# A change to a kernel

A Trainium2 kernel in Tile for eight cores. Each change is traced through the code before it is run; then its result is given, and at the end why.

## The inputs

From the reference program:

~~~python
kernel_name = 'mk_early_fusion_d1_tok_img1024_r4_6d58b0'
~~~

The reference program's inputs, by name, type and shape, before any split over the cores:

~~~text
x: bfloat16 [64, 3, 96, 96]
txt: bfloat16 [64, 32, 256]
L0_tok_W: bfloat16 [256, 768]
L0_tok_b: bfloat16 [256]
L0_tok_cls_token: bfloat16 [1, 1, 256]
L0_tok_pos_embedding: bfloat16 [1, 37, 256]
L0_attn_Wqkv: bfloat16 [256, 768]
L0_attn_bqkv: bfloat16 [768]
L0_attn_Wout: bfloat16 [256, 256]
L0_attn_bout: bfloat16 [256]
L0_ffn_wg: bfloat16 [256, 8]
L0_ffn_w1: bfloat16 [8, 256, 1024]
L0_ffn_b1: bfloat16 [8, 1024]
L0_ffn_w2: bfloat16 [8, 1024, 256]
L0_ffn_b2: bfloat16 [8, 256]
~~~

## The kernel

This version passes the check below. Lines that stand in the diff are not repeated here, as marked.

~~~python
import concourse.bass as bass
import concourse.tile as tile
from concourse import mybir
from concourse.libnrt import TRN2_NUM_CORES_PER_NODE, PhysicalAddress, get_dma_mask_from_physical, logical_to_physical_core_id
from concourse.masks import make_identity
from concourse.kernels.custom_comms.mesh import tile_mesh_allgather_device
F32 = mybir.dt.float32
BF = mybir.dt.bfloat16
U32 = mybir.dt.uint32
ALU = mybir.AluOpType
ACTF = mybir.ActivationFunctionType
AX = mybir.AxisListType
NT = 552
NTP = 640
E = 8
C = 192
CH = 96
CAP = 1104.0
GROUPS = [list(range(8))]
NP = [128, 128, 108, 108, 80]
def local_to_global():
    t = [[b * 69 + 37 + n for b in range(4 * i, 4 * i + 4) for n in range(32)] for i in range(2)]
    t += [[b * 69 + 1 + n for b in bs for n in range(36)] for bs in ((0, 1, 2), (3, 4, 5), (6, 7))]
    t[4] += [b * 69 for b in range(8)]
    return t
def input_shard_spec():
    s = (("core_a", "core_b", "hbm"), None, None)
    return {"x": s + (None,), "txt": s}
def kernel(tc, ins, outs):
    nc = tc.nc
    out = outs[0]
    x, txt = ins["x"], ins["txt"]
    pid = nc.vector.partition_id()
    nc.scalar.preload_act_table_set("natural_log_exp_and_others")
    with tc.sbuf_pool(name="const", bufs=1) as cp, tc.sbuf_pool(name="sb", bufs=1) as sb, \
            tc.tile_pool(name="dr", bufs=1, space=bass.MemoryType.DRAM) as dr, \
            tc.sbuf_pool(name="pP", bufs=2) as pPool:
        ea_cm = tc.sbuf_pool(name="ea", bufs=1)
        ea = ea_cm.__enter__()
        xs = [ea.tile([96, 768], BF, name=f"xs{c}") for c in range(3)]
# ... lines 41 to 61 stand in the diff
        nc.sync.dma_start(out=Wout[:], in_=ins["L0_attn_Wout"].rearrange("(c p) e -> p c e", p=128))
        wg = sb.tile([128, 2, 8], BF, name="wg")
        nc.sync.dma_start(out=wg[:], in_=ins["L0_ffn_wg"].rearrange("(c p) e -> p c e", p=128))
        b2 = sb.tile([8, 256], BF, name="b2")
        nc.sync.dma_start(out=b2[:], in_=ins["L0_ffn_b2"][:, :])
        w1 = [sb.tile([128, 2, 1024], BF, name=f"w1_{e}") for e in range(E)]
        w2 = [sb.tile([128, 8, 256], BF, name=f"w2_{e}") for e in range(E)]
        for e in range(E):
            nc.sync.dma_start(out=w1[e][:], in_=ins["L0_ffn_w1"][e].rearrange("(c p) h -> p c h", p=128))
# ... lines 71 to 79 stand in the diff
        eps = cp.tile([128, 1], F32, name="eps")
        nc.vector.memset(eps[:], 1e-5)
        S = ea.tile([39, 3, 128], BF, name="S")
        nc.gpsimd.memset(S[:], 0.0)
        def pick(ap, pattern, base):
            nc.gpsimd.affine_select(out=ap, in_=ap, pattern=pattern, compare_op=ALU.not_equal, fill=1.0, base=base,
                                    channel_multiplier=1)
        for j, nb in enumerate((3, 3, 2)):
            sv = S[:, j, 0:36 * nb].rearrange("k (b n) -> k b n", b=nb)
            pick(sv, [[0, nb], [-1, 36]], -1)
# ... lines 90 to 95 stand in the diff
            nc.gpsimd.iota(ap, pattern=pattern, base=base, channel_multiplier=0, allow_small_or_imprecise_dtypes=True)
        iota(origr[:, 0:2, :].rearrange("p t (b n) -> p (t b) n", b=4), [[69, 8], [1, 32]], 37)
        for j, nb in enumerate((3, 3, 2)):
            iota(origr[:, 2 + j, 0:36 * nb].rearrange("p (b n) -> p b n", b=nb), [[69, nb], [1, 36]], 1 + 207 * j)
# ... lines 100 to 117 stand in the diff
        iota8 = cp.tile([128, 8], F32, name="iota8")
        iota(iota8[:], [[1, 8]], 0)
        iotap = cp.tile([128, 2], F32, name="iotap")
        nc.gpsimd.iota(iotap[:], pattern=[[CH, 2]], base=0, channel_multiplier=1, allow_small_or_imprecise_dtypes=True)
        rmask = cp.tile([128, 8, 8], F32, name="rmask")
        nc.gpsimd.memset(rmask[:], 1.0)
        nc.gpsimd.affine_select(out=rmask[:], in_=rmask[:], pattern=[[1, 8], [-1, 8]], compare_op=ALU.is_gt,
# ... lines 125 to 137 stand in the diff
        VT = sb.tile([128, 2, 33], F32, name="VT")
        wgf = sb.tile([128, 2, 8], F32, name="wgf")
        xnT = ea.tile([128, 2, NTP], BF, name="xnT")
        hres = ea.tile([128, 5, 256], F32, name="hres")
        kvw = ea.tile([128, 5, 256], BF, name="kvw")
        kn = sb.tile([128, 5], F32, name="kn")
        selrk = sb.tile([128, 5, 8], BF, name="selrk")
        qb = ea.tile([128, 2, NTP], BF, name="qb")
        sqq = ea.tile([128, 2, NTP], BF, name="sqq")
        qk = ea.tile([128, 2, NTP], BF, name="qk")
        nc.vector.memset(qk[:, :, 256:NTP], 0.0)
        h2 = ea.tile([128, 5, 256], F32, name="h2")
        h2b = sb.tile([128, 5, 256], BF, name="h2b")
        h2T = ea.tile([128, 5, 2, 128], F32, name="h2T")
        tm = sb.tile([128, 5, 256], BF, name="tm")
        with tc.psum_pool(name="ps", bufs=8) as pp, tc.sbuf_pool(name="wk", bufs=3) as wk:
            def ps(shape, dt, nm):
                return pp.tile(shape, dt, name=nm, tag="ps")
            def rsqrt(out_, in_, bias=None):
                nc.scalar.activation(out=out_, in_=in_, func=ACTF.Ln, **({} if bias is None else {"bias": bias}))
                nc.scalar.activation(out=out_, in_=out_, func=ACTF.Exp, scale=-0.5)
            def stats(src):
                st = wk.tile([128, 6], F32, name="st")
                nc.vector.bn_stats(out=st[:], in_=src)
                mv = wk.tile([128, 2], F32, name="mv")
                nc.vector.bn_aggr(out=mv[:], in_=st[:])
# ... lines 164 to 197 stand in the diff
                        nc.tensor.matmul(qps[:], lhsT=Wqkv[:, c, m * 128:m * 128 + 128], rhs=xnT[:, c, t0:t1],
# ... lines 199 to 219 stand in the diff
                for s in range(2):
# ... lines 221 to 273 stand in the diff
            mv2 = sb.tile([128, 5, 2], F32, name="mv2")
            lg = sb.tile([128, 5, 8], F32, name="lg")
            nc.vector.tensor_copy(out=lg[:], in_=lps[:])
            mx = sb.tile([128, 5, 8], F32, name="mx")
            ix = sb.tile([128, 5, 8], U32, name="ix")
            for i in range(5):
                nc.vector.max(out=mx[:, i, :], in_=lg[:, i, :])
                nc.vector.max_index(out=ix[:, i, :], in_max=mx[:, i, :], in_values=lg[:, i, :])
            ixf = sb.tile([128, 5, 2], F32, name="ixf")
            nc.vector.tensor_copy(out=ixf[:], in_=ix[:, :, 0:2])
            M = sb.tile([128, 5, 2, 8], BF, name="M")
            for k in range(2):
                nc.vector.tensor_tensor(out=M[:, :, k, :], in0=iota8[:].unsqueeze(1).to_broadcast([128, 5, 8]),
                                        in1=ixf[:, :, k:k + 1].to_broadcast([128, 5, 8]), op=ALU.is_equal)
            Ms = sb.tile([128, 5, 8], BF, name="Ms")
            nc.vector.tensor_tensor(out=Ms[:], in0=M[:, :, 0], in1=M[:, :, 1], op=ALU.add)
            rps = ps([128, 5, 8], F32, "rps")
            for i in range(5):
# ... lines 292 to 298 stand in the diff
            nc.vector.tensor_tensor(out=sp[:], in0=rps[:], in1=big[:], op=ALU.add)
            def build_P(e):
                P = pPool.tile([128, 5, C], BF, name="P")
                for i in range(5):
                    nc.vector.tensor_scalar(out=P[:, i, :], in0=iotaC[:], scalar1=sp[:, i, e:e + 1], scalar2=None, op0=ALU.is_equal)
                return P
            for i in range(5):
                st = wk.tile([128, 6], F32, name="st")
                nc.vector.bn_stats(out=st[:], in_=h2[:, i])
                nc.vector.bn_aggr(out=mv2[:, i], in_=st[:])
            rsqrt(rs2[:], mv2[:, :, 1], eps[:])
            nm = sb.tile([128, 5], F32, name="nm")
            nc.vector.scalar_tensor_tensor(out=nm[:], in0=mv2[:, :, 0], scalar=-1.0, in1=rs2[:], op0=ALU.mult, op1=ALU.mult)
            for i in range(5):
# ... lines 313 to 339 stand in the diff
                                     start=False, stop=(i == 4), skip_group_check=True)
            rank = sb.tile([128, 6, 2, 8], F32, name="rank")
            nc.vector.tensor_copy(out=rank[:].rearrange("p i k e -> p i (k e)"), in_=kps[:])
            every = sb.tile([1, 8, 16], F32, name="every")
            mine = sb.tile([1, 16], F32, name="mine")
            nc.vector.tensor_copy(out=mine[:], in_=rank[0:1, 5].rearrange("p k e -> p (k e)"))
            tile_mesh_allgather_device(tc, every[:], mine[:], "R p f -> S p R f", replica_groups=GROUPS)
            mymask = cp.tile([128, 8], F32, name="mymask")
            nc.vector.tensor_copy(out=mymask[:], in_=rmask[:].rearrange("p q r -> p (q r)")[:, bass.ds(pid * 8, 8)])
            onesf = cp.tile([1, 128], F32, name="onesf")
            nc.vector.memset(onesf[:], 1.0)
            dl = sb.tile([128, 5, 8], F32, name="dl")
            nc.vector.tensor_tensor(out=dl[:], in0=mx[:], in1=mx[:, :, 0:1].to_broadcast([128, 5, 8]), op=ALU.subtract)
            nc.vector.tensor_tensor(out=dl[:], in0=dl[:], in1=rs2[:].unsqueeze(2).to_broadcast([128, 5, 8]), op=ALU.mult)
            ex = sb.tile([128, 5, 8], F32, name="ex")
            nc.scalar.activation(out=ex[:], in_=dl[:], func=ACTF.Exp)
            z = sb.tile([128, 5], F32, name="z")
            nc.vector.tensor_reduce(out=z[:], in_=ex[:], axis=AX.X, op=ALU.add)
            s2 = sb.tile([128, 5], F32, name="s2")
            nc.vector.tensor_reduce(out=s2[:], in_=ex[:, :, 0:2], axis=AX.X, op=ALU.add)
            nc.vector.scalar_tensor_tensor(out=s2[:], in0=z[:], scalar=1e-9, in1=s2[:], op0=ALU.mult, op1=ALU.max)
# ... lines 361 to 367 stand in the diff
            evm = sb.tile([128, 8, 16], F32, name="evm")
            nc.vector.tensor_tensor(out=evm[:], in0=ev[:], in1=mymask[:].unsqueeze(2).to_broadcast([128, 8, 16]), op=ALU.mult)
            base = sb.tile([128, 2, 8], F32, name="base")
            nc.vector.tensor_reduce(out=base[:].rearrange("p k e -> p (k e)"), in_=evm[:].rearrange("p r f -> p f r"), axis=AX.X, op=ALU.add)
            t1 = sb.tile([128, 8], F32, name="t1")
            nc.vector.tensor_reduce(out=t1[:], in_=ev[:, :, 0:8].rearrange("p r f -> p f r"), axis=AX.X, op=ALU.add)
            nc.vector.tensor_tensor(out=base[:, 1], in0=base[:, 1], in1=t1[:], op=ALU.add)
            gk = sb.tile([128, 5, 2, 8], F32, name="gk")
            for k in range(2):
                nc.vector.tensor_tensor(out=gk[:, :, k], in0=rank[:, 0:5, k],
                                        in1=base[:, k:k + 1].to_broadcast([128, 5, 8]), op=ALU.add)
                nc.vector.scalar_tensor_tensor(out=gk[:, :, k], in0=gk[:, :, k], scalar=CAP, in1=M[:, 0:5, k], op0=ALU.is_lt, op1=ALU.mult)
                nc.vector.tensor_tensor(out=gk[:, :, k], in0=gk[:, :, k],
                                        in1=gv[:, :, k:k + 1].to_broadcast([128, 5, 8]), op=ALU.mult)
# ... lines 382 to 437 stand in the diff
                                 skip_group_check=True)
                nc.vector.tensor_copy(out=ob[:, i, :], in_=acc[:, i, :])
            allo = fin.tile([128, 8, 1280], BF, name="allo")
            nc.gpsimd.memset(allo[:], 0.0)
            flat = ob[:].rearrange("p i d -> p (i d)")
            with tc.collective(replica_groups=GROUPS, shared_outs=[allo[:]], sems=8) as cc:
                for arm in tc.SwitchCoreId([mybir.EngineType.Pool], n=TRN2_NUM_CORES_PER_NODE):
                    r = arm.logical % 8
                    dst = logical_to_physical_core_id(arm.logical - r)
                    if r:
                        pa = PhysicalAddress.from_phys(dst)
                        cc.remote_dma(allo[:, r, :], flat, remote_sem=cc.sems[r], pid=pa.pnc, routing_id=pa.rid,
                                      dma_engine_mask=get_dma_mask_from_physical(arm.pa.phys, dst))
                    else:
                        cc.wait_entry_barrier(synchronizes=[allo[:]])
                        for s in range(1, 8):
                            m = get_dma_mask_from_physical(logical_to_physical_core_id(arm.logical + s), dst)
                            cc.wait_inc(cc.sems[s], bin(m).count("1"), acquire=[allo[:, s, :]])
            of = out.rearrange("b t d -> (b t) d")
            for r in range(8):
                eng = nc.sync if r % 2 == 0 else nc.scalar
                av = allo[:, r, :].rearrange("p (i d) -> p i d", i=5) if r else ob
                eng.dma_start(out=of[r * NT:r * NT + 512].rearrange("(i p) d -> p i d", p=128), in_=av[:, 0:4, :])
                eng.dma_start(out=of[r * NT + 512:r * NT + NT], in_=av[0:40, 4, :])
~~~

## The check

Each version is built for the chip and then run in the instruction-level simulator with its race detector on. The run must end, and the outputs must be finite and agree with the reference within bounds. A version can fail by a data race, a semaphore race, a deadlock, NaN or inf, wrong values, a read of memory that it has not written, or a refusal by the build. The simulator fills memory that was never written with NaN and refuses most reads of bytes that still belong to an earlier tile. Tile gives a tile its slot at its first write; tiles of one tag take their slots in the order in which the code first writes them, while other ready work may be reordered; a deadlock over slots is found when the kernel is built.

## Change 1, to the kernel above

~~~diff
--- before.py
+++ after.py
@@ -41,21 +41,21 @@
         for c, eng in enumerate((nc.sync, nc.scalar, nc.sync)):
             eng.dma_start(out=xs[c][:], in_=x[:, c].rearrange("b (r s) w -> b r (s w)", s=8))
         T = ea.tile([128, 2, 256], BF, name="T")
-        nc.scalar.dma_start(out=T[:], in_=txt.rearrange("(t b) n d -> (b n) t d", t=2))
         Wn = ea.tile([128, 2, 768], BF, name="Wn")
-        nc.sync.dma_start(out=Wn[:], in_=ins["L0_tok_W"].rearrange("(h p) d -> p h d", p=128))
+        nc.scalar.dma_start(out=Wn[:], in_=ins["L0_tok_W"].rearrange("(h p) d -> p h d", p=128))
+        nc.sync.dma_start(out=T[:], in_=txt.rearrange("(t b) n d -> (b n) t d", t=2))
+        V = ea.tile([39, 256], BF, name="V")
+        nc.scalar.dma_start(out=V[0:37], in_=ins["L0_tok_pos_embedding"][0])
+        nc.gpsimd.dma_start(out=V[37:38], in_=ins["L0_tok_cls_token"][0])
+        nc.gpsimd.dma_start(out=V[38:39], in_=ins["L0_tok_b"].rearrange("(o d) -> o d", o=1))
         Wqkv = ea.tile([128, 2, 768], BF, name="Wqkv")
-        nc.scalar.dma_start(out=Wqkv[:], in_=ins["L0_attn_Wqkv"].rearrange("(c p) e -> p c e", p=128))
+        nc.sync.dma_start(out=Wqkv[:], in_=ins["L0_attn_Wqkv"].rearrange("(c p) e -> p c e", p=128))
         bqkv = ins["L0_attn_bqkv"].rearrange("(o d) -> o d", o=1)
         bkv = ea.tile([1, 512], BF, name="bkv")
         nc.sync.dma_start(out=bkv[:], in_=bqkv[:, 256:768])
-        V = ea.tile([39, 256], BF, name="V")
-        nc.sync.dma_start(out=V[0:37], in_=ins["L0_tok_pos_embedding"][0])
-        nc.scalar.dma_start(out=V[37:38], in_=ins["L0_tok_cls_token"][0])
-        nc.sync.dma_start(out=V[38:39], in_=ins["L0_tok_b"].rearrange("(o d) -> o d", o=1))
         Vb = ea.tile([33, 256], BF, name="Vb")
+        nc.gpsimd.dma_start(out=Vb[32:33], in_=bqkv[:, 0:256])
         nc.sync.dma_start(out=Vb[0:32], in_=ins["L0_ffn_b1"].rearrange("e (j d) -> (e j) d", j=4))
-        nc.sync.dma_start(out=Vb[32:33], in_=bqkv[:, 0:256])
         boutB = ea.tile([128, 256], BF, name="boutB")
         nc.sync.dma_start(out=boutB[:], in_=ins["L0_attn_bout"][:].partition_broadcast(128))
         Wout = ea.tile([128, 2, 256], BF, name="Wout")
@@ -71,9 +71,7 @@
             nc.sync.dma_start(out=w2[e][:], in_=ins["L0_ffn_w2"][e].rearrange("(c p) d -> p c d", p=128))
         ident = cp.tile([128, 128], BF, name="ident")
         make_identity(nc, ident[:])
-        identf = cp.tile([128, 128], F32, name="identf")
-        nc.vector.tensor_copy(out=identf[:], in_=ident[:])
-        ones = cp.tile([128, 128], BF, name="ones")
+        ones = cp.tile([128, 512], BF, name="ones")
         nc.vector.memset(ones[:], 1.0)
         avgf = cp.tile([128, 128], F32, name="avgf")
         nc.vector.memset(avgf[:], 1.0 / 256)
@@ -90,6 +88,8 @@
             pick(sv, [[0, nb], [0, 36]], -38)
         pick(S[:, 2, 72:80], [[0, 8]], 0)
         pick(S[:, 2, 72:80], [[0, 8]], -37)
+        identf = cp.tile([128, 128], F32, name="identf")
+        nc.gpsimd.tensor_copy(out=identf[:], in_=ident[:])
         origr = ea.tile([128, 5, 128], F32, name="origr")
         nc.vector.memset(origr[:], 2000.0)
         def iota(ap, pattern, base):
@@ -100,18 +100,10 @@
         iota(origr[:, 4, 72:80], [[69, 8]], 0)
         otmp = ea.tile([128, 5, 128], F32, name="otmp")
         nc.gpsimd.tensor_tensor(out=otmp[:], in0=origr[:], in1=identf[:].unsqueeze(1).to_broadcast([128, 5, 128]), op=ALU.mult)
-        origc = cp.tile([128, 5], F32, name="origc")
-        nc.vector.tensor_reduce(out=origc[:], in_=otmp[:], axis=AX.X, op=ALU.add)
         iota69 = cp.tile([128, 8], F32, name="iota69")
         iota(iota69[:], [[69, 8]], 0)
-        sel = cp.tile([128, 5, 8], F32, name="sel")
-        sel2 = cp.tile([128, 5, 8], F32, name="sel2")
-        nc.vector.tensor_tensor(out=sel[:], in0=origc[:].unsqueeze(2).to_broadcast([128, 5, 8]),
-                                in1=iota69[:].unsqueeze(1).to_broadcast([128, 5, 8]), op=ALU.subtract)
-        nc.vector.tensor_scalar(out=sel2[:], in0=sel[:], scalar1=69.0, scalar2=None, op0=ALU.is_lt)
-        nc.vector.scalar_tensor_tensor(out=sel[:], in0=sel[:], scalar=0.0, in1=sel2[:], op0=ALU.is_ge, op1=ALU.mult)
         U = cp.tile([128, 128], BF, name="U")
-        nc.gpsimd.affine_select(out=U[:], in_=ones[:], pattern=[[1, 128]], compare_op=ALU.is_gt, fill=0.0,
+        nc.gpsimd.affine_select(out=U[:], in_=ones[:, 0:128], pattern=[[1, 128]], compare_op=ALU.is_gt, fill=0.0,
                                 base=0, channel_multiplier=-1)
         iotaC = cp.tile([128, C], BF, name="iotaC")
         iota(iotaC[:], [[1, C]], 0)
@@ -125,13 +117,22 @@
                                 fill=0.0, base=0, channel_multiplier=0)
         iotaN = ea.tile([128, NTP], F32, name="iotaN")
         iota(iotaN[:], [[1, NTP]], 0)
+        origc = cp.tile([128, 5], F32, name="origc")
         Perm = cp.tile([128, 5, NTP], BF, name="Perm")
-        L = ea.tile([128, 5, NTP], BF, name="L")
-        for i in range(5):
-            nc.gpsimd.tensor_scalar(out=Perm[:, i], in0=iotaN[:], scalar1=origc[:, i:i + 1], scalar2=None, op0=ALU.is_equal)
-        for i in range(5):
-            nc.gpsimd.tensor_scalar(out=L[:, i], in0=origr[:].rearrange("p j q -> p (j q)"), scalar1=origc[:, i:i + 1],
-                                    scalar2=None, op0=ALU.is_gt)
+        L = cp.tile([128, 5, NTP], BF, name="L")
+        sel = cp.tile([128, 5, 8], F32, name="sel")
+        sel2 = cp.tile([128, 5, 8], F32, name="sel2")
+        def order_consts():
+            nc.vector.tensor_reduce(out=origc[:], in_=otmp[:], axis=AX.X, op=ALU.add)
+            nc.vector.tensor_tensor(out=sel[:], in0=origc[:].unsqueeze(2).to_broadcast([128, 5, 8]),
+                                    in1=iota69[:].unsqueeze(1).to_broadcast([128, 5, 8]), op=ALU.subtract)
+            nc.vector.tensor_scalar(out=sel2[:], in0=sel[:], scalar1=69.0, scalar2=None, op0=ALU.is_lt)
+            nc.vector.scalar_tensor_tensor(out=sel[:], in0=sel[:], scalar=0.0, in1=sel2[:], op0=ALU.is_ge, op1=ALU.mult)
+            for i in range(5):
+                nc.gpsimd.tensor_scalar(out=Perm[:, i], in0=iotaN[:], scalar1=origc[:, i:i + 1], scalar2=None, op0=ALU.is_equal)
+            for i in range(5):
+                nc.gpsimd.tensor_scalar(out=L[:, i], in0=origr[:].rearrange("p j q -> p (j q)"), scalar1=origc[:, i:i + 1],
+                                        scalar2=None, op0=ALU.is_gt)
         xq = ea.tile([96, 3, 6, 8, 16], BF, name="xq")
         xT = ea.tile([128, 3, 2, 288], BF, name="xT")
         Wt = ea.tile([128, 6, 256], BF, name="Wt")
@@ -164,34 +165,35 @@
                 rs = wk.tile([128, 1], F32, name="rs")
                 rsqrt(rs[:], mv[:, 1:2], eps[:])
                 return mv, rs
-            kvT = ps([128, 2, 8], F32, "kvT")
-            qnp = ps([128, 5], F32, "qnp")
+            warm = ps([128, 512], F32, "warm")
+            for _ in range(7):
+                nc.tensor.matmul(warm[:], lhsT=ones[:, 0:128], rhs=ones[:], start=True, stop=True)
             def ln_tile(i, src):
                 mv, rs = stats(src)
                 xn = wk.tile([128, 256], BF, name="xn")
                 nc.vector.tensor_scalar(out=xn[:], in0=src, scalar1=mv[:, 0:1], scalar2=rs[:], op0=ALU.subtract, op1=ALU.mult)
+                return xn
+            def ln_transpose(i, xn):
                 tps = ps([128, 2, 128], BF, "tps")
                 for c in range(2):
                     nc.tensor.transpose(tps[:, c, :], xn[:, c * 128:c * 128 + 128], ident[:])
                 nc.scalar.copy(out=xnT[:, :, i * 128:i * 128 + 128], in_=tps[:])
+            def residual(i, src):
                 nc.vector.tensor_tensor(out=hres[:, i], in0=src, in1=boutB[:], op=ALU.add)
-            def kv_tile(i):
+            def kv_mm(i):
                 kvp = ps([128, 512], F32, "kvp")
-                nc.tensor.matmul(kvp[:], lhsT=ones[0:1, :], rhs=bkv[:], start=True, stop=False)
+                nc.tensor.matmul(kvp[:], lhsT=ones[0:1, 0:128], rhs=bkv[:], start=True, stop=False)
                 for c in range(2):
                     nc.tensor.matmul(kvp[:], lhsT=xnT[:, c, i * 128:i * 128 + 128], rhs=Wqkv[:, c, 256:768],
                                      start=False, stop=(c == 1))
-                junk = wk.tile([128, 256], BF, name="junk")
-                nc.scalar.activation(out=junk[:], in_=kvp[:, 0:256], func=ACTF.Square, accum_out=kn[:, i:i + 1])
                 ks = wk.tile([128, 256], BF, name="ks")
                 nc.scalar.copy(out=ks[:], in_=kvp[:, 0:256])
                 nc.vector.tensor_tensor(out=kvw[:, i], in0=ks[:], in1=kvp[:, 256:512], op=ALU.mult)
+                junk = wk.tile([128, 256], BF, name="junk")
+                nc.scalar.activation(out=junk[:], in_=kvp[:, 0:256], func=ACTF.Square, accum_out=kn[:, i:i + 1])
                 rsqrt(kn[:, i:i + 1], kn[:, i:i + 1])
                 nc.vector.tensor_scalar(out=selrk[:, i], in0=sel[:, i], scalar1=kn[:, i:i + 1], scalar2=None, op0=ALU.mult)
-                for c in range(2):
-                    nc.tensor.matmul(kvT[:, c, :], lhsT=kvw[0:NP[i], i, c * 128:c * 128 + 128], rhs=selrk[0:NP[i], i],
-                                     start=(i == 0 and c == 0), stop=(i == 4), skip_group_check=True)
-            def q_cols(t0, t1):
+            def q_mm(t0, t1):
                 for m in range(2):
                     qps = ps([128, t1 - t0], F32, "qps")
                     for c in range(2):
@@ -199,21 +201,9 @@
                                          start=(c == 0), stop=(c == 1))
                     nc.vector.tensor_scalar(out=qb[:, m, t0:t1], in0=qps[:], scalar1=VT[:, m, 32:33], scalar2=None, op0=ALU.add)
                     nc.scalar.activation(out=sqq[:, m, t0:t1], in_=qps[:], func=ACTF.Square, bias=VT[:, m, 32:33])
-                for i in range(t0 // 128, t1 // 128):
-                    for c in range(2):
-                        nc.tensor.matmul(qnp[:, i:i + 1], lhsT=sqq[:, c, i * 128:i * 128 + 128], rhs=ones[:, 0:1],
-                                         start=(i == 0 and c == 0), stop=(c == 1), skip_group_check=True)
-            for i in range(2):
-                ln_tile(i, T[:, i, :])
-            for c in range(3):
-                v = xs[c][:].rearrange("r (s w q) -> r w s q", s=8, w=6)
-                (nc.scalar.copy if c == 1 else nc.vector.tensor_copy)(out=xq[:, c], in_=v)
-            for c in range(2):
-                wps = ps([128, 6, 128], BF, "wps")
-                for q in range(6):
-                    nc.tensor.transpose(wps[:, q, :], Wn[:, c, q * 128:q * 128 + 128], ident[:])
-                nc.scalar.copy(out=Wt[:, :, c * 128:c * 128 + 128], in_=wps[:])
-            for c in range(3):
+            def permute(c, eng):
+                eng(out=xq[:, c], in_=xs[c][:].rearrange("r (s w q) -> r w s q", s=8, w=6))
+            def x_transpose(c):
                 xps = ps([128, 6, 96], BF, "xps")
                 for w in range(6):
                     nc.tensor.transpose(xps[:, w, :], xq[:, c, w].rearrange("r s q -> r (s q)"), ident[0:96, 0:96])
@@ -221,53 +211,101 @@
                     o = xT[:, c, s, :].rearrange("p (r w) -> p r w", w=6)
                     v = xps[:].rearrange("p w (r s) -> p s r w", s=2)[:, s]
                     (nc.vector.tensor_copy if s == 0 else nc.scalar.copy)(out=o, in_=v)
+            def w_transpose(c):
+                wps = ps([128, 6, 128], BF, "wps")
+                for q in range(6):
+                    nc.tensor.transpose(wps[:, q, :], Wn[:, c, q * 128:q * 128 + 128], ident[:])
+                nc.scalar.copy(out=Wt[:, 0:3, c * 128:c * 128 + 128], in_=wps[:, 0:3])
+                nc.vector.tensor_copy(out=Wt[:, 3:6, c * 128:c * 128 + 128], in_=wps[:, 3:6])
+            hsrc = {0: T[:, 0, :], 1: T[:, 1, :]}
+            def patches(j):
+                n = (108, 108, 72)[j]
+                hps = ps([128, 256], F32, "hps")
+                for q in range(6):
+                    nc.tensor.matmul(hps[0:n], lhsT=xT[:, q // 2, q % 2, 108 * j:108 * j + n], rhs=Wt[:, q, :],
+                                     start=(q == 0), stop=False, skip_group_check=True)
+                nc.tensor.matmul(hps[:], lhsT=S[:, j, :], rhs=V[:], start=False, stop=True, skip_group_check=True)
+                hsrc[2 + j] = hps[:]
+            permute(0, nc.vector.tensor_copy)
+            permute(1, nc.scalar.copy)
+            permute(2, nc.vector.tensor_copy)
+            x_transpose(0)
+            x_transpose(1)
+            x_transpose(2)
+            xn = {}
+            w_transpose(0)
+            w_transpose(1)
+            for i in range(2):
+                xn[i] = ln_tile(i, hsrc[i])
+            patches(0)
+            ln_transpose(0, xn[0])
+            ln_transpose(1, xn[1])
+            xn[2] = ln_tile(2, hsrc[2])
+            patches(1)
+            xn[3] = ln_tile(3, hsrc[3])
+            patches(2)
+            xn[4] = ln_tile(4, hsrc[4])
+            order_consts()
             vps = ps([128, 2, 34], BF, "vps")
             for c in range(2):
                 nc.tensor.transpose(vps[:, c, 0:33], Vb[:, c * 128:c * 128 + 128], ident[0:33, 0:33])
             nc.vector.tensor_copy(out=VT[:], in_=vps[:, :, 0:33])
-            for j, n in enumerate((108, 108, 72)):
-                hps = ps([128, 256], F32, "hps")
-                nc.tensor.matmul(hps[:], lhsT=S[:, j, :], rhs=V[:], start=True, stop=False, skip_group_check=True)
-                for q in range(6):
-                    nc.tensor.matmul(hps[0:n], lhsT=xT[:, q // 2, q % 2, 108 * j:108 * j + n], rhs=Wt[:, q, :],
-                                     start=False, stop=(q == 5), skip_group_check=True)
-                ln_tile(2 + j, hps[:])
-                if j == 0:
-                    for i in range(2):
-                        kv_tile(i)
-                    q_cols(0, 256)
-            nc.vector.tensor_copy(out=wgf[:], in_=wg[:])
-            gps = ps([128, 8], F32, "gps")
+            kv_mm(0)
+            ln_transpose(2, xn[2])
+            residual(2, hsrc[2])
+            kv_mm(1)
+            ln_transpose(3, xn[3])
+            residual(3, hsrc[3])
+            kv_mm(2)
+            ln_transpose(4, xn[4])
+            residual(4, hsrc[4])
+            kv_mm(3)
+            kv_mm(4)
+            q_mm(0, 256)
+            q_mm(256, 640)
+            kvT = ps([128, 2, 8], F32, "kvT")
             for c in range(2):
-                nc.tensor.matmul(gps[:], lhsT=avgf[:], rhs=wgf[:, c], start=(c == 0), stop=(c == 1))
-            nc.vector.tensor_tensor(out=wgf[:], in0=wgf[:], in1=gps[:].unsqueeze(1).to_broadcast([128, 2, 8]), op=ALU.subtract)
-            for i in range(2, 5):
-                kv_tile(i)
-            q_cols(256, 640)
-            rq = sb.tile([128, 5], F32, name="rq")
-            rsqrt(rq[:], qnp[:])
+                for i in range(5):
+                    nc.tensor.matmul(kvT[:, c, :], lhsT=kvw[0:NP[i], i, c * 128:c * 128 + 128], rhs=selrk[0:NP[i], i],
+                                     start=(i == 0 and c == 0), stop=(i == 4), skip_group_check=True)
+            qnp = ps([128, 5], F32, "qnp")
+            for i in range(5):
+                for c in range(2):
+                    nc.tensor.matmul(qnp[:, i:i + 1], lhsT=sqq[:, c, i * 128:i * 128 + 128], rhs=ones[:, 0:1],
+                                     start=(i == 0 and c == 0), stop=(c == 1), skip_group_check=True)
             kvs = sb.tile([128, 2, 8], BF, name="kvs")
             nc.vector.tensor_copy(out=kvs[:], in_=kvT[:])
             def times_kv(eng, c, t0, b0, nb, n):
                 f = lambda a: a[:, c, t0:t0 + nb * n].rearrange("p (b n) -> p b n", b=nb)
                 eng.tensor_tensor(out=f(qk), in0=f(qb), in1=kvs[:, c, b0:b0 + nb].unsqueeze(2).to_broadcast([128, nb, n]), op=ALU.mult)
             for c in range(2):
-                times_kv(nc.gpsimd, c, 256, 0, 3, 36)
                 times_kv(nc.vector, c, 0, 0, 8, 32)
+                times_kv(nc.gpsimd, c, 512, 6, 2, 36)
+                times_kv(nc.gpsimd, c, 584, 0, 8, 1)
             for c in range(2):
-                times_kv(nc.gpsimd, c, 384, 3, 3, 36)
-                times_kv(nc.vector, c, 512, 6, 2, 36)
-                times_kv(nc.vector, c, 584, 0, 8, 1)
-            lps = ps([128, 5, 8], F32, "lps")
+                times_kv(nc.vector, c, 256, 0, 3, 36)
+                times_kv(nc.vector, c, 384, 3, 3, 36)
+            rq = sb.tile([128, 5], F32, name="rq")
+            rsqrt(rq[:], qnp[:])
+            for i in range(2):
+                residual(i, hsrc[i])
+            nc.vector.tensor_copy(out=wgf[:], in_=wg[:])
+            gps = ps([128, 8], F32, "gps")
+            for c in range(2):
+                nc.tensor.matmul(gps[:], lhsT=avgf[:], rhs=wgf[:, c], start=(c == 0), stop=(c == 1))
+            nc.vector.tensor_tensor(out=wgf[:], in0=wgf[:], in1=gps[:].unsqueeze(1).to_broadcast([128, 2, 8]), op=ALU.subtract)
             for i in range(5):
                 ops_ = ps([128, 256], F32, "ops_")
                 for c in range(2):
                     nc.tensor.matmul(ops_[:], lhsT=qk[:, c, i * 128:i * 128 + 128], rhs=Wout[:, c, :], start=(c == 0), stop=(c == 1))
                 nc.vector.scalar_tensor_tensor(out=h2[:, i], in0=ops_[:], scalar=rq[:, i:i + 1], in1=hres[:, i], op0=ALU.mult, op1=ALU.add)
+            for i in range(5):
                 hps = ps([128, 2, 128], F32, "h2ps")
                 for c in range(2):
                     nc.tensor.transpose(hps[:, c, :], h2[:, i, c * 128:c * 128 + 128], identf[:])
                 nc.scalar.copy(out=h2T[:, i], in_=hps[:])
+            lps = ps([128, 5, 8], F32, "lps")
+            for i in range(5):
                 for c in range(2):
                     nc.tensor.matmul(lps[:, i, :], lhsT=h2T[:, i, c], rhs=wgf[:, c], start=(c == 0), stop=(c == 1))
             rs2 = sb.tile([128, 5], F32, name="rs2")
@@ -292,7 +330,7 @@
                 nc.tensor.matmul(rps[:, i, :], lhsT=U[:], rhs=Ms[:, i], start=(i == 0), stop=(i == 0), skip_group_check=True)
             for i in range(4):
                 for j in range(i + 1, 5):
-                    nc.tensor.matmul(rps[:, j, :], lhsT=ones[0:NP[i], :], rhs=Ms[0:NP[i], i], start=False, stop=(i == j - 1), skip_group_check=True)
+                    nc.tensor.matmul(rps[:, j, :], lhsT=ones[0:NP[i], 0:128], rhs=Ms[0:NP[i], i], start=False, stop=(i == j - 1), skip_group_check=True)
             big = sb.tile([128, 5, 8], F32, name="big")
             nc.vector.tensor_scalar(out=big[:], in0=Ms[:], scalar1=-1000.0, scalar2=1000.0, op0=ALU.mult, op1=ALU.add)
             sp = sb.tile([128, 5, 8], F32, name="sp")
@@ -313,27 +351,72 @@
                 nc.scalar.activation(out=tm[:, i], in_=h2[:, i], func=ACTF.Identity, scale=rs2[:, i:i + 1], bias=nm[:, i:i + 1])
                 nc.gpsimd.tensor_copy(out=h2b[:, i], in_=h2[:, i])
             Pe = {0: build_P(0)}
+            nc.scalar.preload_act_table_set("gelu_and_others")
+        ea_cm.__exit__(None, None, None)
+        with tc.psum_pool(name="ps2", bufs=1) as pp, tc.psum_pool(name="ps3", bufs=2) as pq, \
+                tc.sbuf_pool(name="ff", bufs=2) as ff, \
+                tc.sbuf_pool(name="fin", bufs=1) as fin:
+            acc = pp.tile([128, 6, 256], F32, name="acc")
+            def gather(e):
+                xps = pp.tile([128, 2, C], F32, name="xps")
+                for c in range(2):
+                    for i in range(5):
+                        nc.tensor.matmul(xps[:, c, :], lhsT=tm[0:NP[i], i, c * 128:c * 128 + 128], rhs=Pe[e][0:NP[i], i, :],
+                                         start=(i == 0), stop=(i == 4))
+                xg = ff.tile([128, 2, C], BF, name="xg")
+                nc.vector.tensor_copy(out=xg[:], in_=xps[:])
+                return xg
+            hTs = {}
+            def layer1(e, xg, part):
+                if part == 0:
+                    hTs[e] = ff.tile([128, 8, C], BF, name="hT")
+                for hc in range(4 * part, 4 * part + 4):
+                    hps = pq.tile([128, C], F32, name="hps")
+                    for c in range(2):
+                        nc.tensor.matmul(hps[:], lhsT=w1[e][:, c, hc * 128:hc * 128 + 128], rhs=xg[:, c, :],
+                                         start=(c == 0), stop=(c == 1))
+                    r = e * 4 + hc // 2
+                    nc.scalar.activation(out=hTs[e][:, hc, :], in_=hps[:], func=ACTF.Gelu, bias=VT[:, hc % 2, r:r + 1])
+            def layer2(e):
+                yps = pp.tile([CH, 2, 256], F32, name="yps")
+                for ch in range(2):
+                    for hc in range(8):
+                        nc.tensor.matmul(yps[:, ch, :], lhsT=hTs[e][:, hc, ch * CH:ch * CH + CH], rhs=w2[e][:, hc, :],
+                                         start=(hc == 0), stop=(hc == 7))
+                yb = ff.tile([CH, 2, 256], BF, name="yb")
+                nc.vector.tensor_copy(out=yb[:], in_=yps[:])
+                return yb
+            def combine(e, yb):
+                PT = ff.tile([CH, 2, NTP], BF, name="PT")
+                for ch in range(2):
+                    nc.vector.scalar_tensor_tensor(out=PT[:, ch, :], in0=spB[:, e, :], scalar=iotap[0:CH, ch:ch + 1],
+                                                   in1=gB[:, e, :], op0=ALU.is_equal, op1=ALU.mult)
+                for i in range(5):
+                    for ch in range(2):
+                        nc.tensor.matmul(acc[:, i, :], lhsT=PT[:, ch, i * 128:i * 128 + 128], rhs=yb[:, ch, :],
+                                         start=False, stop=False, skip_group_check=True)
             def row_bcast(src, nm):
                 sbf = sb.tile([128, 5, 8], BF, name=nm + "b")
                 nc.vector.tensor_copy(out=sbf[:], in_=src[:])
-                tps = [ps([8, 512], F32, nm + "ps0"), ps([8, 128], F32, nm + "ps1")]
                 rowT = sb.tile([8, NTP], BF, name=nm + "T")
-                for t, (a, b) in enumerate(((0, 512), (512, 640))):
+                for a, b in ((0, 320), (320, 640)):
+                    tps = pp.tile([8, 320], F32, name="misc", tag="misc")
                     for i in range(5):
-                        nc.tensor.matmul(tps[t][:], lhsT=sbf[0:NP[i], i], rhs=Perm[0:NP[i], i, a:b], start=(i == 0), stop=(i == 4))
-                    nc.scalar.copy(out=rowT[:, a:b], in_=tps[t][:])
+                        nc.tensor.matmul(tps[:], lhsT=sbf[0:NP[i], i], rhs=Perm[0:NP[i], i, a:b], start=(i == 0), stop=(i == 4))
+                    nc.vector.tensor_copy(out=rowT[:, a:b], in_=tps[:])
                 dd = dr.tile([8, NTP], BF, name=nm + "D")
-                nc.scalar.dma_start(out=dd[:], in_=rowT[:])
+                nc.sync.dma_start(out=dd[:], in_=rowT[:])
                 bb = sb.tile([CH, E, NTP], BF, name=nm + "B")
-                nc.scalar.dma_start(out=bb[:].rearrange("p e t -> p (e t)"),
-                                    in_=dd[:].rearrange("e t -> (e t)").partition_broadcast(CH))
+                for e0, e1 in ((0, 2), (2, 8)):
+                    nc.sync.dma_start(out=bb[:, e0:e1].rearrange("p e t -> p (e t)"),
+                                      in_=dd[e0:e1].rearrange("e t -> (e t)").partition_broadcast(CH))
                 return rowT, bb
-            _, spB = row_bcast(sp, "sp")
-            kps = ps([128, 6, 16], F32, "kps")
+            xg = gather(0)
+            kps = pp.tile([128, 6, 16], F32, name="misc", tag="misc")
             first = True
             Mf = M[:].rearrange("p i k e -> p i (k e)")
             for i in range(5):
-                nc.tensor.matmul(kps[:, 5, :], lhsT=ones[0:NP[i], :], rhs=Mf[0:NP[i], i], start=(i == 0), stop=(i == 4), skip_group_check=True)
+                nc.tensor.matmul(kps[:, 5, :], lhsT=ones[0:NP[i], 0:128], rhs=Mf[0:NP[i], i], start=(i == 0), stop=(i == 4), skip_group_check=True)
             for j in range(5):
                 for i in range(5):
                     nc.tensor.matmul(kps[:, j, :], lhsT=L[0:NP[i], i, j * 128:j * 128 + 128], rhs=Mf[0:NP[i], i],
@@ -361,7 +444,19 @@
             nc.vector.reciprocal(out=s2[:], in_=s2[:])
             gv = sb.tile([128, 5, 2], F32, name="gv")
             nc.vector.tensor_tensor(out=gv[:], in0=ex[:, :, 0:2], in1=s2[:].unsqueeze(2).to_broadcast([128, 5, 2]), op=ALU.mult)
-            evp = ps([128, 128], F32, "evp")
+            _, spB = row_bcast(sp, "sp")
+            layer1(0, xg, 0)
+            l2g = local_to_global()
+            for j in range(5):
+                hit = [i for i in range(5) if any(t // 128 == j for t in l2g[i])]
+                for n, i in enumerate(hit):
+                    nc.tensor.matmul(acc[:, j, :], lhsT=Perm[0:NP[i], i, j * 128:j * 128 + 128], rhs=h2b[0:NP[i], i],
+                                     start=(n == 0 and j % 2 == 0), stop=False, skip_group_check=True)
+            layer1(0, xg, 1)
+            Pe[1] = build_P(1)
+            xg = gather(1)
+            yb = layer2(0)
+            evp = pp.tile([128, 128], F32, name="misc", tag="misc")
             nc.tensor.matmul(evp[:], lhsT=onesf[:], rhs=every[:].rearrange("p r f -> p (r f)"), start=True, stop=True)
             ev = sb.tile([128, 8, 16], F32, name="ev")
             nc.vector.tensor_copy(out=ev[:].rearrange("p r f -> p (r f)"), in_=evp[:])
@@ -382,56 +477,15 @@
             g = sb.tile([128, 5, 8], F32, name="g")
             nc.vector.tensor_tensor(out=g[:], in0=gk[:, :, 0], in1=gk[:, :, 1], op=ALU.add)
             gT, gB = row_bcast(g, "g")
-        ea_cm.__exit__(None, None, None)
-        with tc.psum_pool(name="ps2", bufs=1) as pp, tc.psum_pool(name="ps3", bufs=2) as pq, \
-                tc.sbuf_pool(name="ff", bufs=2) as ff, \
-                tc.sbuf_pool(name="fin", bufs=1) as fin:
-            acc = pp.tile([128, 6, 256], F32, name="acc")
-            l2g = local_to_global()
-            for j in range(5):
-                hit = [i for i in range(5) if any(t // 128 == j for t in l2g[i])]
-                for n, i in enumerate(hit):
-                    nc.tensor.matmul(acc[:, j, :], lhsT=Perm[0:NP[i], i, j * 128:j * 128 + 128], rhs=h2b[0:NP[i], i],
-                                     start=(n == 0 and j % 2 == 0), stop=False, skip_group_check=True)
-            def gather(e):
-                xps = pp.tile([128, 2, C], F32, name="xps")
-                for c in range(2):
-                    for i in range(5):
-                        nc.tensor.matmul(xps[:, c, :], lhsT=tm[0:NP[i], i, c * 128:c * 128 + 128], rhs=Pe[e][0:NP[i], i, :],
-                                         start=(i == 0), stop=(i == 4))
-                xg = ff.tile([128, 2, C], BF, name="xg")
-                nc.vector.tensor_copy(out=xg[:], in_=xps[:])
-                return xg
-            xg = gather(0)
-            pend = None
-            for e in range(E):
+            for e in range(1, E):
+                layer1(e, xg, 0)
+                layer1(e, xg, 1)
+                combine(e - 1, yb)
                 if e + 1 < E:
                     Pe[e + 1] = build_P(e + 1)
-                nxt = gather(e + 1) if e + 1 < E else None
-                hT = ff.tile([128, 8, C], BF, name="hT")
-                for hc in range(8):
-                    hps = pq.tile([128, C], F32, name="hps")
-                    for c in range(2):
-                        nc.tensor.matmul(hps[:], lhsT=w1[e][:, c, hc * 128:hc * 128 + 128], rhs=xg[:, c, :],
-                                         start=(c == 0), stop=(c == 1))
-                    r = e * 4 + hc // 2
-                    nc.scalar.activation(out=hT[:, hc, :], in_=hps[:], func=ACTF.Gelu, bias=VT[:, hc % 2, r:r + 1])
-                yps = pp.tile([CH, 2, 256], F32, name="yps")
-                for ch in range(2):
-                    for hc in range(8):
-                        nc.tensor.matmul(yps[:, ch, :], lhsT=hT[:, hc, ch * CH:ch * CH + CH], rhs=w2[e][:, hc, :],
-                                         start=(hc == 0), stop=(hc == 7))
-                yb = ff.tile([CH, 2, 256], BF, name="yb")
-                nc.vector.tensor_copy(out=yb[:], in_=yps[:])
-                PT = ff.tile([CH, 2, NTP], BF, name="PT")
-                for ch in range(2):
-                    nc.vector.scalar_tensor_tensor(out=PT[:, ch, :], in0=spB[:, e, :], scalar=iotap[0:CH, ch:ch + 1],
-                                                   in1=gB[:, e, :], op0=ALU.is_equal, op1=ALU.mult)
-                for i in range(5):
-                    for ch in range(2):
-                        nc.tensor.matmul(acc[:, i, :], lhsT=PT[:, ch, i * 128:i * 128 + 128], rhs=yb[:, ch, :],
-                                         start=False, stop=False, skip_group_check=True)
-                xg = nxt
+                    xg = gather(e + 1)
+                yb = layer2(e)
+            combine(E - 1, yb)
             ob = fin.tile([128, 5, 256], BF, name="ob")
             for i in range(5):
                 nc.tensor.matmul(acc[:, i, :], lhsT=gT[:, i * 128:i * 128 + 128], rhs=b2[:], start=False, stop=True,
~~~

### Trace

1. Hunks in order.
 - Loads: queues swapped for `T`, `Wn`, `V`, `Wqkv`, `Vb`; some go to gpsimd.
 - Constants: `ones` becomes [128,512]; `identf` is copied on gpsimd after `pick`; `L` moves from `ea` to `cp`; `origc`, `sel`, `Perm`, `L` are filled in `order_consts()`.
 - Phase 1: `warm` matmuls; `ln_tile` splits into `ln_tile`, `ln_transpose`, `residual`; `kv_tile` and `q_cols` become `kv_mm`, `q_mm`; the `kvT` and `qnp` matmuls follow in their own loops. `patches(j)` puts the six patch matmuls first and the `S`/`V` matmul last.
 - Tail of phase 1: `h2` transposes and `lps` split into loops; gelu table preload.
 - Phase 2: `row_bcast`, `kps`, `evp` use a PSUM tag `misc`; the expert loop is split into `layer1`, `layer2`, `combine`.

2. Do renamed or moved constants have writers before readers? `identf` is written from `ident` after `make_identity` and before `otmp` reads it; both operands are SBUF, legal for gpsimd. `origc` is first written in `order_consts`, before `sel`, `Perm` and `L` read it. `selrk` in `kv_mm(0)` reads `sel`, and `order_consts()` stands above that call. Every narrow reader of `ones` became `ones[:, 0:128]`, `ones[0:1, 0:128]` or `ones[0:NP[i], 0:128]`; `qnp` still takes `ones[:, 0:1]`.

3. Does anything in `ea` get read after `ea_cm.__exit__`? `kps` reads `L`, now in `cp`; `row_bcast` reads `Perm` in `cp`; `gather` reads `tm`, and the `acc` seeding reads `h2b`, both in `sb`. `VT`, `M` and `rs2` are in `sb`. The move of `L` closes this one.

4. Slots of `xn` (tag in `wk`, bufs=3). Writes run xn0, xn1, xn2, xn3, xn4. `ln_transpose(0)` and `ln_transpose(1)` are written before xn2. xn3 takes xn0's slot and xn4 takes xn1's, both already consumed; live at most xn2, xn3, xn4. Three slots suffice, so no cycle.

5. Slots of PSUM tag `ps` (8). First writes: warm, xps×3, wps×2, hps0, tps0, tps1, hps1, hps2, vps, kvp0, tps2, and so on. The long holders are hps0..2, each held until its `residual`. Three held out of eight leaves five to circulate. No deadlock.

6. Phase 2 banks: `acc` 6×1024 = 6144 B = 3 banks, `xps` 1, `yps` 1, `misc` 1 (largest 1280 B), `hps` 2. Sum 8, exactly full. `misc` is used as kps, sp halves, evp, g halves; each is read out by a vector copy before the next write, so one slot serves.

7. Expert loop: first trip e=1 runs layer1(1), combine(0) with `spB`, `gB` both assigned above, P2 in the slot of P0 (gather(0) done), gather(2), layer2(1). A middle trip e=4: P5 takes P3's slot, whose gather(3) is past. Last e=7: no build, then combine(7). `hT`, `xg`, `yb` and `PT` each have two slots, enough at every trip.

8. `kvT` with c outside: c=0,i=0 starts and clears the bank's bits; c=1,i=0 lacks start, finds clear bits on its own columns, overwrites, then accumulates. Output covers 128 partitions each time, so the reorder is sound.

9. `patches`. Old order: `nc.tensor.matmul(hps[:], lhsT=S[:, j, :], ... start=True` wrote all 128 partitions, then `hps[0:n]` accumulated. New: `hps[0:n]` with `start=(q == 0)`, then `nc.tensor.matmul(hps[:], lhsT=S[:, j, :], rhs=V[:], start=False`. What does the last matmul find on partitions n..127? No instruction of this tile has written them. j=0: n=108, quadrants 0 to 3 are cleared, then written. The Trainium skill's PSUM page says that any matmul write sets the bit for the whole quadrant and column, leaving inactive partitions' data untouched, so a later matmul without start adds onto stale data there. Partitions 108..127 therefore accumulate onto whatever the bank held.

10. j=2: n=72, three quadrants (0..95) are cleared and set; partitions 96..127 are not cleared at all. Partitions 72..79 carry the class tokens (`pick(S[:, 2, 72:80]`), and `NP[4]` = 80 makes them live rows. Their quadrant is 64..95, whose bits the q=0 matmul set. So class token plus old bytes results. Could the padding rows be harmless? For j=0 they mostly are, since `0:NP[i]` cuts them, but `bn_stats` over `hps[:]` still reads them; for j=2 the live rows are hit.

11. What do the old bytes hold? hps0 is the seventh tile of the tag: if it takes a fresh bank, bytes never written; hps1 and hps2 come tenth and eleventh and must reuse banks of `warm`, `xps` or similar, so bytes of an earlier tile. An add there is a read of memory the tile does not own. If bits were kept per element and happened to be clear after a bf16 transpose, overwrite would rescue it; the measured quadrant rule says otherwise.

12. Rest: `warm` is never read and each matmul starts and stops; `wps` halves go to disjoint `Wt` slices; Exp after the gelu preload gets its load when the kernel is built. Nothing further is found.

13. Weighing: the only fault is the start on `hps[0:n]` followed by a full-height accumulate. It is met on every schedule, at the first `patches(0)`. It should show first as an accumulate reading bytes never written or left by an earlier tile; NaN or wrong class-token values would be the same fault seen later. The forecast is a refused read.

Verdict before the run: it reads memory that it has not written, or goes out of bounds (chance of passing: 17 in 100).

### Result

The version read memory that it had not written, or went out of bounds.

~~~text
concourse.bass_interp.WorkerFailure: Worker process crashed during simulation: 1 (exit code 1), 2 (exit code 1), 3 (exit code 1), 4 (exit code 1), 5 (exit code 1), 6 (exit code 1), 7 (exit code 1), 8 (exit code 1)
Worker 1 raised RuntimeError: Attempt to read data for psum tensor hps_338 (id: 7) accessed memory that's partially uninitialized
(The other workers' errors are in this exception's `raised`, and on stderr.)
~~~

## Trying a fix

Step 9 found this fault. `hps_338` is likely a tile of `patches`: partitions n..127, above the 108 or 72 written, are the "partially uninitialized" part. The full-height `S`/`V` matmul must open the group with start, as it alone writes all 128 partitions. Id 7 is unexplained.

~~~diff
--- before.py
+++ after.py
@@ -222,8 +222,8 @@
                 n = (108, 108, 72)[j]
                 hps = ps([128, 256], F32, "hps")
+                nc.tensor.matmul(hps[:], lhsT=S[:, j, :], rhs=V[:], start=True, stop=False, skip_group_check=True)
                 for q in range(6):
                     nc.tensor.matmul(hps[0:n], lhsT=xT[:, q // 2, q % 2, 108 * j:108 * j + n], rhs=Wt[:, q, :],
-                                     start=(q == 0), stop=False, skip_group_check=True)
-                nc.tensor.matmul(hps[:], lhsT=S[:, j, :], rhs=V[:], start=False, stop=True, skip_group_check=True)
+                                     start=False, stop=(q == 5), skip_group_check=True)
                 hsrc[2 + j] = hps[:]
             permute(0, nc.vector.tensor_copy)
~~~

The first matmul now clears and writes all four quadrants of `hps`, so the six patch matmuls add onto owned values and `bn_stats` reads written rows. No tile, slot or byte is added. The rest of the change has not run past this point, so phase 2 with its `misc` slot, the expert split and the values could hide a second fault; the counts recounted for them hold. Chance of passing: 88 in 100.

The patched version passed the check.

The run confirms that opening each `hps` group with the full-height `S`/`V` matmul satisfies the check; the patched version was not run on a chip. The patch alters only `patches`, and the refused read is gone with it, so `hps_338` was one of its tiles and not one of the `hps` tiles of phase 2. The patch cures the fault. It gives up placing that matmul last, so the patch matmuls now also need `S` and `V`. "must open the group with start" is too strong: another full-height starting write, such as a zero matmul, would also serve. The other hunks passed only together.

## Why change 1 failed

The deciding rule comes from the Trainium skill's PSUM page. A start clears the bank's written-bits on the quadrants it writes. Any matmul write then sets them for its columns on all 32 partitions of those quadrants, leaving inactive partitions' data untouched. Before change 1 the full-height matmul carried the start, so every row had a value before the shorter matmuls added to theirs.

By that page a chip would compute wrong values too: at j=2 the class-token rows share quadrant 64..95 with the patches, so they gain stale data. Not run on a chip.

The trace in hindsight. Step 9 decided it, and step 10 found the live rows. Their quadrant counts hold, and so does step 11's place of hps0, hps1 and hps2 in the tag: seventh, tenth and eleventh.

Step 11 has one condition that is needless at j=0: "happened to be clear after a bf16 transpose". No transpose is needed there: the q=0 start itself clears all four quadrants, so bits kept per element would be clear in 108..127 and the last matmul would overwrite. At j=2 the start leaves 96..127 uncleared, so there the bits would still depend on the bank's last use.

Step 11 left open whether the bytes were unwritten or an earlier tile's; the message says uninitialized. Step 13's NaN or wrong class tokens did not come first. No second fault showed. The bank sum in step 6, 3+1+1+1+2 = 8, holds, and the patched version passed with phase 2 unchanged.

To carry over. When the matmuls of one PSUM accumulation group are reordered, check that the one carrying `start` covers every partition that later matmuls of the group write. On trn2 a shorter start sets the written-bits of its whole last 32-partition quadrant, so the rows of that quadrant beyond the start are added onto old bytes. Zeros written over the uncovered rows before the group also serve, because adding to zero and overwriting give the same value.
